# A change to a kernel

A Trainium2 kernel in Tile for eight cores. Each change is traced through the code before it is run; then its result is given, and at the end why.

## The inputs

From the reference program:

~~~python
kernel_name = 'mk_prb_d1_jaxref_r4_321df6'
_drawn_inputs = setup_float32
def setup_float32(seed: int=0):
    np.random.seed(seed)
    _w = jnp.asarray
    def _L0_attn_setup():
        import jax, jax.numpy as jnp
        import numpy as np
        NUM_HEADS = 16
        ROPE_BASE = 10000.0
        def _rotate_half(x):
            half = x.shape[-1] // 2
            x1, x2 = (x[..., :half], x[..., half:])
            return jnp.concatenate((-x2, x1), axis=-1)
        def _rope_cos_sin(seq_len, dim, dtype):
            inv_freq = 1.0 / ROPE_BASE ** (jnp.arange(0, dim, 2, dtype=jnp.float32) / dim)
            t = jnp.arange(seq_len, dtype=jnp.float32)
            freqs = jnp.einsum('i,j->ij', t, inv_freq)
            emb = jnp.concatenate((freqs, freqs), axis=-1)
            return (emb.astype(dtype), None)
        key = jax.random.key(0)
        k1, k2, k3 = jax.random.split(key, 3)
        B, S, D = (4, 256, 512)
        return {'hidden_states': jax.random.normal(k1, (B, S, D), dtype=jnp.float32), 'w_qkv': jax.random.normal(k2, (3 * D, D), dtype=jnp.float32) * 0.02, 'b_qkv': jax.random.normal(k3, (3 * D,), dtype=jnp.float32) * 0.02}
    _L0_attn_in = _L0_attn_setup()
    def _L0_ffn_setup():
        import jax, jax.numpy as jnp
        import numpy as np
        GROUP_SIZE = 64
        def ternary_quant(w_fp32, g=GROUP_SIZE):
            w = w_fp32.astype(jnp.bfloat16)
            w_g = w.reshape(-1, g)
            scale = jnp.clip(jnp.mean(jnp.abs(w_g), axis=-1, keepdims=True), 1e-08, None)
            q = jnp.clip(jnp.round(w_g / scale), -1, 1)
            w_hat = (q * scale).reshape(w.shape)
            return w + jax.lax.stop_gradient(w_hat - w)
        def rms_norm(x):
            eps = jnp.finfo(x.dtype).eps.astype(jnp.float32)
            xf = x.astype(jnp.float32)
            inv = jax.lax.rsqrt(jnp.mean(xf * xf, axis=-1, keepdims=True) + eps)
            return (xf * inv).astype(x.dtype)
        key = jax.random.key(0)
        k1, k2, k3 = jax.random.split(key, 3)
        B, S, D = (2, 512, 512)
        H = 4 * D
        x = jax.random.normal(k1, (B, S, D), dtype=jnp.float32).astype(jnp.bfloat16)
        w_gate_up = jax.random.normal(k2, (2 * H, D), dtype=jnp.float32) * 0.02
        w_proj = jax.random.normal(k3, (D, H), dtype=jnp.float32) * 0.02
        return {'x': x, 'w_gate_up': w_gate_up, 'w_proj': w_proj}
    _L0_ffn_in = _L0_ffn_setup()
    _d = {'L0_attn_hidden_states': _L0_attn_in['hidden_states'], 'L0_attn_w_qkv': _L0_attn_in['w_qkv'], 'L0_attn_b_qkv': _L0_attn_in['b_qkv'], 'L0_ffn_w_gate_up': _L0_ffn_in['w_gate_up'], 'L0_ffn_w_proj': _L0_ffn_in['w_proj']}
    _x0 = _d['L0_attn_hidden_states']
    _d['L0_attn_hidden_states'] = jax.random.normal(jax.random.fold_in(jax.random.key(0), 1), (1, 4096, 512), dtype=_x0.dtype)
    del _x0
    return _d
def setup_float32(seed=0):
    import zlib
    import numpy as np
    out = dict(_drawn_inputs(seed))
    spreads = {}
    factors = {'L0_attn_w_qkv': 2.983, 'L0_attn_b_qkv': 3.284}
    for name, (base, spread) in spreads.items():
        noise = np.random.default_rng([zlib.crc32(name.encode()), seed]).standard_normal(out[name].shape)
        drawn = base * np.exp(spread * noise) if base else spread * noise
        out[name] = jnp.asarray(drawn.astype(out[name].dtype))
    for name, factor in factors.items():
        out[name] = (out[name] * factor).astype(out[name].dtype)
    return out
def setup_inputs():
    return {k: jnp.asarray(v).astype(jnp.bfloat16) for k, v in setup_float32(0).items()}
~~~

## The kernel

This version passes the check below. Parts that the changes do not touch are left out, as marked.

~~~python
import math
import numpy as np
import concourse.bass as bass
from concourse import mybir
F32 = mybir.dt.float32
BF = mybir.dt.bfloat16
I32 = mybir.dt.int32
ALU = mybir.AluOpType
ACT = mybir.ActivationFunctionType
AX = mybir.AxisListType
ENG = mybir.EngineType
GROUPS = [list(range(8))]
EIGHT = ("core_a", "core_b", "hbm")
S, D, HD = 4096, 512, 32
SCALE = 1.0 / math.sqrt(HD)
TOP = 86.0
PAIR_LIMIT = (TOP / SCALE) ** 2 * 0.97
VS = 2.0 ** -20
L_LOW, L_HIGH, L_FLOOR = VS * math.exp(-50.0), VS * math.exp(TOP - 0.5), 1e-32
MAGIC = 12582912.0
LN_EPS = 1e-5
RMS_EPS = float(np.finfo(np.float32).eps)
def input_shard_spec():
    return {
        "L0_attn_w_qkv": (EIGHT, None),
        "L0_attn_b_qkv": (EIGHT,),
        "L0_ffn_w_gate_up": (EIGHT, None),
        "L0_ffn_w_proj": (None, EIGHT),
    }
def rope_tables():
    inv = 1.0 / 10000.0 ** (np.arange(0, HD, 2, dtype=np.float32) / HD)
    ang = np.arange(S, dtype=np.float32)[None, :] * inv.astype(np.float32)[:, None]
    cos, sin = np.cos(ang), np.sin(ang)
    c = np.concatenate([cos, cos], 0)
    s = np.concatenate([-sin, sin], 0)
    return np.tile(c, (4, 1)).astype(np.float32), np.tile(s, (4, 1)).astype(np.float32)
def kernel(tc, ins, outs):
# ... lines 38 to 44 left out
    cos_d = nc.inline_tensor(cosn.astype(ml_dtypes.bfloat16), name="rope_cos")
    sin_d = nc.inline_tensor(sinn.astype(ml_dtypes.bfloat16), name="rope_sin")
    id_d = nc.inline_tensor(np.eye(128).astype(ml_dtypes.bfloat16), name="ident")
    bones_d = nc.inline_tensor(np.kron(np.eye(4), np.ones((32, 1))).astype(ml_dtypes.bfloat16), name="bones")
    PSUM = bass.MemoryType.PSUM
    with (
        tc.tile_pool(name="const", bufs=1) as cp,
        tc.tile_pool(name="work", bufs=2) as wk,
        tc.tile_pool(name="pp", bufs=6) as ppool,
        tc.tile_pool(name="psS", bufs=3, space=PSUM) as psS,
        tc.tile_pool(name="psV", bufs=1, space=PSUM) as psV,
        tc.tile_pool(name="psF", bufs=1, space=PSUM) as psF,
        tc.tile_pool(name="scratch", bufs=1, space=bass.MemoryType.DRAM) as dp,
    ):
        xT = [cp.tile([128, 8, 4, 128], BF, name=f"xT{i}") for i in range(4)]
        orecv = [xT[s // 2][:, 4 * (s % 2):4 * (s % 2) + 4].rearrange("p r k t -> p (r k t)").rearrange("p (r f) -> p r f", r=8)
                 for s in range(8)]
        wgu = cp.tile([128, 4, 8, 4, 128], BF, name="wgu")
        wp = cp.tile([128, 8, 2, 512], BF, name="wp")
        frecv = [cp.tile([128, 8, 64], BF, name=f"frecv{i}") for i in range(4)]
        fsend = [cp.tile([128, 8, 64], BF, name=f"fsend{i}") for i in range(4)]
        QK = cp.tile([128, S], BF, name="QK")
        KQ = cp.tile([128, S], BF, name="KQ")
        V = cp.tile([128, 32, 2, 33], BF, name="V")
        hT = cp.tile([128, 16, 512], BF, name="hT")
        xn, gu_raw, gu_q, guT = (hT[:, 4 * a:4 * a + 4, :] for a in range(4))
        mine = cp.tile([128, 4, 4, 128], BF, name="mine")
        xt = cp.tile([128, 4, 512], BF, name="xt")
        attn = cp.tile([128, 8, 256], BF, name="attn")
        qk_d = dp.tile([128, S], BF, name="qk_d")
        wp_raw = cp.tile([128, 4, 256], BF, name="wp_raw")
        wp_q = cp.tile([128, 4, 256], BF, name="wp_q")
        wpT = cp.tile([128, 2, 512], BF, name="wpT")
        ident = cp.tile([128, 128], BF, name="ident")
        bones = cp.tile([128, 4], BF, name="bones")
        wq_raw = cp.tile([128, 512], BF, name="wq_raw")
        wv_raw = cp.tile([64, 512], BF, name="wv_raw")
        wA = cp.tile([128, 4, 128], BF, name="wA")
        wV = cp.tile([128, 4, 64], BF, name="wV")
        bqk = cp.tile([128, 1], BF, name="bqk")
        bcol = cp.tile([128, 1], F32, name="bcol")
        bv = cp.tile([128, 64], BF, name="bv")
        bvs = cp.tile([128, 64], F32, name="bvs")
        mhalf = cp.tile([128, 4], F32, name="mhalf")
        cmask = cp.tile([128, 2, 128], F32, name="cmask")
        onesrow = cp.tile([1, 128], BF, name="onesrow")
        ones32 = cp.tile([128, 128], F32, name="ones32")
        ssacc = cp.tile([128, 512], F32, name="ssacc")
        rr = cp.tile([128, 4], F32, name="rr")
        rstd = cp.tile([128, 4], F32, name="rstd")
        kp = cp.tile([1, 2], F32, name="kp")
        run = cp.tile([1, 1], F32, name="run")
        lall = cp.tile([128, 64], F32, name="lall")
        gfin = cp.tile([128, 1], F32, name="gfin")
        cnt = cp.tile([128, 1], I32, name="cnt")
        order = tc.manual_schedule()
        order.__enter__()
        pid = nc.sync.partition_id()
        nc.gpsimd.memset(mhalf[:], -0.5)
        x4 = x[0].rearrange("(i t) c -> t i c", i=4)
        nc.sync.dma_start(out=xt[:, 0, :], in_=x4[bass.ds(pid * 128, 128), 0, :])
        nc.sync.dma_start(out=xt[:, 1:4, :], in_=x4[bass.ds(pid * 128, 128), 1:4, :])
        nc.scalar.dma_start(out=ident[:], in_=id_d[:, :])
        wsrc = wqkv[:, :].rearrange("(h t d) c -> t h d c", h=2, t=3)
# ... lines 109 to 111 left out
        cs = [None] * 8
        def load_cs(j):
            cs[j] = wk.tile([128, 2, 512], BF, name="cs", bufs=4)
            nc.sync.dma_start(out=cs[j][:, 0, :], in_=cos_d[:, 512 * j:512 * j + 512])
            nc.sync.dma_start(out=cs[j][:, 1, :], in_=sin_d[:, 512 * j:512 * j + 512])
        with nc.allow_non_contiguous_dma(reason="bias columns"):
            bsrc = bqkv[:].rearrange("(h t d) -> t h d", h=2, t=3)
            for t in range(2):
                nc.gpsimd.dma_start(out=bqk[64 * t:64 * t + 64, :], in_=bsrc[t].unsqueeze(2))
            nc.gpsimd.dma_start(out=bv[:].rearrange("p (h d) -> p h d", h=2), in_=bsrc[2].partition_broadcast(128))
        nc.sync.dma_start(out=gu_raw[:], in_=wgu_in[:, :].rearrange("(m p) c -> p m c", p=128))
        load_cs(0)
        load_cs(1)
        nc.sync.dma_start(out=bones[:], in_=bones_d[:, :])
        nc.sync.dma_start(out=wp_raw[:], in_=wp_in[:, :].rearrange("(m p) c -> p m c", p=128))
        load_cs(2)
        load_cs(3)
        warm = cp.tile([1, 1], F32, name="warm")
        nc.vector.memset(warm[:], 0.0)
        nc.scalar.activation(warm[:], warm[:], ACT.Exp)
        nc.vector.memset(onesrow[:], 1.0)
        nc.vector.memset(ones32[:], 1.0)
        nc.vector.memset(kp[:], 0.0)
        nc.vector.memset(run[:], 0.0)
        nc.vector.memset(gfin[:], 1.0)
        coll = tc.collective(
            replica_groups=GROUPS, sems=21,
            shared_outs=[*(t[:] for t in xT), wgu[:], wp[:], *(t[:] for t in frecv)])
        with coll as cc:
            def gather(sem, dst, src, dst_tile):
                inc = cc.remote_dma_broadcast_einops(dst, src, remote_sem=cc.sems[sem], repeat="R p f -> S p R f")
                cc.wait_inc(cc.sems[sem], inc, acquire=[dst_tile])
            tq = psS.tile([128, 4, 128], BF, name="tq", tag="S")
            for kd in range(4):
                nc.tensor.transpose(tq[:, kd, :], wq_raw[:, 128 * kd:128 * kd + 128], ident[:])
            tv = psS.tile([128, 4, 64], BF, name="tv", tag="S")
            for kd in range(4):
# ... lines 149 to 152 left out
            def ln_stats(i):
                st = wk.tile([128, 6], F32, name="st")
                mv = wk.tile([128, 2], F32, name="mv", bufs=4)
                nc.vector.bn_stats(st[:], xt[:, i, :])
                nc.vector.bn_aggr(mv[:], st[:])
                nc.vector.tensor_scalar(mv[:, 1:2], mv[:, 1:2], LN_EPS, None, op0=ALU.add)
                nc.gpsimd.tensor_tensor(rstd[:, i:i + 1], mv[:, 1:2], mhalf[:, 0:1], op=ALU.pow)
                mvs.append(mv)
            def ln_apply(i):
                nc.vector.tensor_scalar(xn[:, i, :], xt[:, i, :], mvs[i][:, 0:1], rstd[:, i:i + 1],
                                        op0=ALU.subtract, op1=ALU.mult)
                tp = psS.tile([128, 4, 128], BF, name="tp", tag="S")
                for kd in range(4):
                    nc.tensor.transpose(tp[:, kd, :], xn[:, i, 128 * kd:128 * kd + 128], ident[:])
                nc.scalar.copy(mine[:, i, :, :], tp[:])
            def send_x(i):
                gather(i, xT[i][:].rearrange("p r k t -> p r (k t)"), mine[:, i, :, :].rearrange("p k t -> p (k t)"), xT[i][:])
            quant = {}
            def quant_a(key, raw, qt, n):
                g = n // 64
                src = raw.rearrange("p (g e) -> p g e", e=64)
                sc = cp.tile([128, g], F32, name=f"sc{key}")
                scb = cp.tile([128, g], BF, name=f"scb{key}")
                inv = cp.tile([128, g], F32, name=f"inv{key}")
                nc.vector.tensor_reduce(sc[:], src, axis=AX.X, op=ALU.add, apply_absolute_value=True)
                nc.vector.tensor_scalar(scb[:], sc[:], 1.0 / 64, 1e-8, op0=ALU.mult, op1=ALU.max)
                nc.vector.reciprocal(inv[:], scb[:])
                q = qt.rearrange("p (g e) -> p g e", e=64)
                nc.gpsimd.tensor_tensor(q, src, inv[:].unsqueeze(2).to_broadcast([128, g, 64]), op=ALU.mult)
                quant[key] = (qt, q, scb, g)
            def quant_b(key):
                qt, q, scb, g = quant[key]
                nc.vector.tensor_scalar(qt, qt, MAGIC, MAGIC, op0=ALU.add, op1=ALU.subtract)
                nc.vector.tensor_scalar(qt, qt, 1.0, -1.0, op0=ALU.min, op1=ALU.max)
                nc.gpsimd.tensor_tensor(q, q, scb[:].unsqueeze(2).to_broadcast([128, g, 64]), op=ALU.mult)
            def gu_send(m):
                tw = psF.tile([128, 4, 128], BF, name="tw", tag="F")
                for kd in range(4):
                    nc.tensor.transpose(tw[:, kd, :], gu_q[:, m, 128 * kd:128 * kd + 128], ident[:])
                dst = guT[:, m, :].rearrange("p (k t) -> p k t", k=4)
                nc.scalar.copy(dst, tw[:])
                gather(4 + m, wgu[:, m].rearrange("p r k t -> p r (k t)"), guT[:, m, :], wgu[:, m])
            def wp_send():
                for hb in range(2):
                    tw = psF.tile([128, 4, 128], BF, name="tw", tag="F")
                    for m in range(4):
                        nc.tensor.transpose(tw[:, m, :], wp_q[:, m, 128 * hb:128 * hb + 128], ident[:])
                    nc.vector.tensor_copy(wpT[:, hb, :], tw[:].rearrange("p m t -> p (m t)"))
                gather(8, wp[:].rearrange("p r k t -> p r (k t)"), wpT[:].rearrange("p k t -> p (k t)"), wp[:])
            raws, qbs, sqs, mxs = {}, {}, {}, {}
            def qk_mm(j, pool, tag):
                i, r0 = j // 2, 4 * (j % 2)
                ps = pool.tile([128, 512], F32, name="ps", tag=tag)
                for kd in range(4):
                    nc.tensor.matmul(ps[:], wA[:, kd, :], xT[i][:, r0:r0 + 4, kd, :], start=kd == 0, stop=kd == 3)
                qb = wk.tile([128, 512], BF, name="qb", bufs=3)
                sq = wk.tile([128, 512], BF, name="sq")
                if j < 2:
                    nc.scalar.activation(qb[:], ps[:], ACT.Identity, bias=bcol[:, 0:1])
                    nc.scalar.activation(sq[:], ps[:], ACT.Square, bias=bcol[:, 0:1])
                else:
                    nc.vector.tensor_scalar(qb[:], ps[:], bcol[:, 0:1], None, op0=ALU.add)
                    nc.gpsimd.tensor_tensor(sq[:], qb[:], qb[:], op=ALU.mult)
                qbs[j], sqs[j] = qb, sq
            def rope(j, between=()):
                between = list(between)
                def fill():
                    if between:
                        between.pop(0)()
                qb = qbs[j]
                sh = wk.tile([128, 512], BF, name="sh")
                t1 = wk.tile([128, 512], BF, name="t1")
                if j % 2 == 0:
                    raws[j // 2] = wk.tile([128, 1024], BF, name="raw")
                raw = raws[j // 2][:, 512 * (j % 2):512 * (j % 2) + 512]
                nc.gpsimd.tensor_tensor(t1[:], qb[:], cs[j][:, 0, :], op=ALU.mult)
                nc.vector.stream_shuffle(sh[:], qb[:], [(a + 16) % 32 for a in range(32)])
                fill()
                nc.vector.tensor_tensor(sh[:], sh[:], cs[j][:, 1, :], op=ALU.mult)
                fill()
                nc.vector.tensor_tensor(raw, t1[:], sh[:], op=ALU.add)
                while between:
                    fill()
                if j + 4 < 8:
                    load_cs(j + 4)
                nc.sync.dma_start(out=qk_d[:, 512 * j:512 * j + 512], in_=raw)
            def swap(sl, eng=None):
                if eng is nc.scalar:
                    nc.scalar.copy(KQ[0:64, sl], QK[64:128, sl])
                    nc.scalar.copy(KQ[64:128, sl], QK[0:64, sl])
                else:
                    nc.vector.tensor_copy(KQ[0:64, sl], QK[64:128, sl])
                    nc.vector.tensor_copy(KQ[64:128, sl], QK[0:64, sl])
            def v_chunk(i, pool, tag):
                ps = pool.tile([128, 8, 64], F32, name="ps", tag=tag)
                for r in range(8):
                    for kd in range(4):
                        nc.tensor.matmul(ps[:, r, :], xT[i][:, r, kd, :], wV[:, kd, :], start=kd == 0, stop=kd == 3)
                nc.vector.tensor_tensor(
                    V[:, 8 * i:8 * i + 8, :, 0:32], ps[:].rearrange("p r (h d) -> p r h d", h=2),
                    bvs[:].rearrange("p (h d) -> p h d", h=2).unsqueeze(1).to_broadcast([128, 8, 2, 32]), op=ALU.add)
            gates = {}
            def norm1(j):
                ps = psF.tile([4, 512], F32, name="ps", tag="F")
                nc.tensor.matmul(ps[:], bones[:], sqs[j][:], start=True, stop=True)
                if j % 2 == 0:
                    mxs[j // 2] = wk.tile([4, 2, 4], BF, name="mx")
                nc.vector.tensor_reduce(mxs[j // 2][:, j % 2, :], ps[:].rearrange("p (b t) -> p b t", b=4), axis=AX.X, op=ALU.max)
            def norm2_ops(i):
                ps = psF.tile([1, 4, 8], F32, name="ps", tag="F")
                q = wk.tile([1, 2, 8], F32, name="row")
                k1, k2, k3, k4 = (wk.tile([1, 2, 9], F32, name=f"kp{a}") for a in range(4))
                pr = wk.tile([1, 2, 8], F32, name="pr")
                rm = wk.tile([1, 1], F32, name="rm")
                gt = wk.tile([1, 1], BF, name="gt")
                gates[i] = gt
                def shift(dst, src, n):
                    def f():
                        nc.vector.tensor_copy(dst[:, :, 0:n], src[:, :, 0:n])
                        nc.vector.tensor_tensor(dst[:, :, n:9], src[:, :, n:9], src[:, :, 0:9 - n], op=ALU.max)
                    return f
                def start():
                    for g in range(4):
                        nc.tensor.matmul(ps[:, g, :], ident[0:4, g:g + 1], mxs[i][:].rearrange("p c b -> p (c b)"), start=True, stop=True)
                    nc.vector.tensor_copy(k1[:, :, 1:9], ps[:, 2:4, :])
                    nc.vector.tensor_copy(k1[:, :, 0], kp[:])
                    nc.vector.tensor_copy(q[:], ps[:, 0:2, :])
                def last():
                    nc.vector.tensor_copy(kp[:], k1[:, :, 8])
                    nc.vector.tensor_tensor(run[:], run[:], rm[:], op=ALU.max)
                    nc.vector.tensor_scalar(gt[:], run[:], PAIR_LIMIT, None, op0=ALU.is_le)
                def prod():
                    nc.vector.tensor_tensor(pr[:], q[:], k1[:, :, 0:8], op=ALU.mult)
                    nc.vector.tensor_reduce(rm[:], pr[:].rearrange("p h b -> p (h b)"), axis=AX.X, op=ALU.max)
                return [start, shift(k2, k1, 1), shift(k3, k2, 2), shift(k4, k3, 4), shift(k1, k4, 8), prod, last]
            def norm2(i):
                for f in norm2_ops(i):
                    f()
            gbs = {}
            def norm3(i):
                ps = psF.tile([128, 1], F32, name="ps", tag="F")
                nc.tensor.matmul(ps[:], onesrow[:], gates[i][:], start=True, stop=True)
                gb = wk.tile([128, 1], F32, name="gb")
                nc.vector.tensor_copy(gb[:], ps[:])
                gbs[i] = gb
            def gate_qk(i, c0, c1, eng=None):
                sl = slice(1024 * i + c0, 1024 * i + c1)
                nc.vector.tensor_scalar(QK[:, sl], raws[i][:, c0:c1], gbs[i][:], None, op0=ALU.mult)
                swap(sl, eng)
            gates_m1 = {}
            def ffn_gate(k):
                m, r = k // 4, k % 4
                ps = psF.tile([128, 512], F32, name="ps", tag="F")
                for kd in range(4):
                    nc.tensor.matmul(ps[:], wgu[:, m, r, kd, :], mine[:, :, kd, :], start=kd == 0, stop=kd == 3)
                gc = wk.tile([128, 512], F32, name="gc")
                nc.vector.tensor_copy(gc[:], ps[:])
                gates_m1[k] = gc
            def ffn_act(k):
                gc = gates_m1[k]
                th = wk.tile([128, 512], F32, name="th")
                nc.scalar.activation(th[:], gc[:], ACT.Tanh, scale=0.5)
                m1 = wk.tile([128, 512], F32, name="m1")
                nc.vector.scalar_tensor_tensor(m1[:], th[:], 1.0, gc[:], op0=ALU.add, op1=ALU.mult)
                gates_m1[k] = m1
            def ffn_up(k):
                m, r = k // 4, k % 4
                hi = 4 * r + m
                ps = psF.tile([128, 512], F32, name="ps", tag="F")
                for kd in range(4):
                    nc.tensor.matmul(ps[:], wgu[:, m, 4 + r, kd, :], mine[:, :, kd, :], start=kd == 0, stop=kd == 3)
                nc.vector.scalar_tensor_tensor(hT[:, hi, :], gates_m1[k][:], 0.5, ps[:], op0=ALU.mult, op1=ALU.mult)
                if k == 0:
                    nc.gpsimd.tensor_tensor(ssacc[:], hT[:, hi, :], hT[:, hi, :], op=ALU.mult)
                else:
                    hsq = wk.tile([128, 512], F32, name="hsq")
                    nc.gpsimd.tensor_tensor(hsq[:], hT[:, hi, :], hT[:, hi, :], op=ALU.mult)
                    nc.gpsimd.tensor_tensor(ssacc[:], ssacc[:], hsq[:], op=ALU.add)
            def ffn_ss():
                ps = psF.tile([128, 4], F32, name="ps", tag="F")
                for tt in range(4):
                    nc.tensor.matmul(ps[:, tt:tt + 1], ssacc[:, 128 * tt:128 * tt + 128], ones32[:, 0:1], start=True, stop=True)
                ssm = wk.tile([128, 4], F32, name="ssm")
                nc.vector.tensor_scalar(ssm[:], ps[:], 1.0 / 2048, RMS_EPS, op0=ALU.mult, op1=ALU.add)
                nc.gpsimd.tensor_tensor(rr[:], ssm[:], mhalf[:], op=ALU.pow)
            proj_ps = {}
            def ffn_proj(tt, part):
                if part == 0:
                    proj_ps[tt] = psF.tile([128, 512], F32, name="ps", tag="F")
                ps = proj_ps[tt]
                for m in range(4 * part, 4 * part + 4):
                    nc.tensor.matmul(ps[:], hT[:, m, 128 * tt:128 * tt + 128], wp[:, m // 2, m % 2, :], start=m == 0, stop=m == 15)
                if part == 3:
                    nc.vector.scalar_tensor_tensor(fsend[tt][:], ps[:].rearrange("p (s f) -> p s f", s=8), rr[:, tt:tt + 1],
                                                   xt[:, tt, :].rearrange("p (s f) -> p s f", s=8), op0=ALU.mult, op1=ALU.add)
                    inc = cc.remote_dma_broadcast_einops(frecv[tt][:], fsend[tt][:], remote_sem=cc.sems[9 + tt], rearrange="R p S f -> S p R f")
                    cc.wait_inc(cc.sems[9 + tt], inc, acquire=[frecv[tt][:]])
# ... lines 350 to 356 left out
            def segs(u):
                s, kind, kb = u
                if kind in ("full", "A"):
                    return [(kb, 0, 0)]
                if kind == "B":
                    return [(kb, 1, 0), (kb + 2, 3, 384)]
                return [(kb, 2, 0)]
            def scores(ns, after_first=None):
                tiles = {}
                for n in ns:
                    u = units[n]
                    s = u[0]
                    g = 64 * (n % 2)
                    kt, qt = (KQ, QK) if g == 0 else (QK, KQ)
                    ps = psS.tile([128, 2, 512], F32, name="sc", tag="S")
                    tiles[n] = ps
                    for h in range(2):
                        p0 = g + 32 * h
                        for kb, qb, col in segs(u):
                            w = 128 * (4 - qb)
                            nc.tensor.matmul(ps[:, h, col:col + w], kt[p0:p0 + 32, 128 * kb:128 * kb + 128],
                                             qt[p0:p0 + 32, 512 * s + 128 * qb:512 * s + 512],
                                             start=True, stop=True, tile_position=(p0, 0))
                for n in ns:
                    u = units[n]
                    ps = tiles[n]
                    if u[1] != "full":
                        for kb, qb, col in segs(u):
                            blk = ps[:, :, col:col + 128]
                            nc.vector.scalar_tensor_tensor(blk, blk, TOP / SCALE, cmask[:], op0=ALU.min, op1=ALU.add)
                    P = ppool.tile([128, 2, 512], BF, name="P")
                    w = 256 if u[1] == "C" else 512
                    nc.scalar.activation(P[:, :, 0:w], ps[:, :, 0:w], ACT.Exp, scale=SCALE)
                    probs[n] = P
                    if after_first is not None:
                        after_first()
                        after_first = None
            acc = {}
            def pv(n):
                u = units[n]
                s = u[0]
                P = probs.pop(n)
                first = s not in acc
                if first:
                    acc[s] = psV.tile([128, 4, 2, 33], F32, name="acc")
                a = acc[s]
                done = n == last[s]
                for kb, qb0, col in segs(u):
                    for h in range(2):
                        for qb in range(qb0, 4):
                            c = col + 128 * (qb - qb0)
                            nc.tensor.matmul(a[:, qb, h, :], P[:, h, c:c + 128], V[:, kb, h, :],
                                             start=first, stop=(done and h == 1 and qb == 3), skip_group_check=True)
                            first = False
                if s == 7 and u[1] == "C":
                    nc.vector.tensor_copy(lall[:, 56:64].rearrange("p (q h) -> p q h", q=4), a[:, :, :, 32])
                if done:
                    av = wk.tile([128, 4, 2, 33], F32, name="av")
                    nc.vector.tensor_copy(av[:], a[:])
                    l = av[:, :, :, 32]
                    if s < 7:
                        nc.vector.tensor_copy(lall[:, 8 * s:8 * s + 8].rearrange("p (q h) -> p q h", q=4), l)
                    rl = wk.tile([128, 4, 2, 1], F32, name="rl")
                    nc.vector.tensor_scalar(rl[:, :, :, 0], l, L_FLOOR, None, op0=ALU.max)
                    nc.vector.reciprocal(rl[:], rl[:])
                    if s == 7:
                        nc.vector.tensor_scalar(rl[:], rl[:], gfin[:], None, op0=ALU.mult)
                    nc.vector.tensor_tensor(attn[:, s, :].rearrange("p (q h d) -> p q h d", q=4, h=2), av[:, :, :, 0:32],
                                            rl[:].to_broadcast([128, 4, 2, 32]), op=ALU.mult)
            def flag():
                lm = wk.tile([128, 2], F32, name="lm")
# ... lines 428 to 431 left out
                nv = wk.tile([1, 1], F32, name="nv")
                nc.vector.tensor_scalar(nv[:], run[:], PAIR_LIMIT, None, op0=ALU.is_gt)
                ps = psF.tile([128, 1], F32, name="ps", tag="F")
# ... lines 435 to 439 left out
            def safe_path():
# ... lines 441 to 444 left out
                P = flat[:, 8192:12288]
                PT = flat[:, 12288:16384].rearrange("p (k t) -> p k t", k=32)
# ... lines 447 to 451 left out
                qidx = wk.tile([128, 4], F32, name="qidx", bufs=1)
# ... lines 453 to 455 left out
                with tc.For_i(0, 32, 1) as qb:
                    for h in range(2):
                        p0 = 32 * h
                        for c in range(4):
                            ps = psS.tile([128, 2, 512], F32, name="sc", tag="S")
# ... lines 461 to 466 left out
                        mxr = wk.tile([128, 1], F32, name="mxr")
# ... lines 468 to 470 left out
                        for c in range(4):
                            tp = psS.tile([128, 8, 128], BF, name="tp", tag="S")
# ... lines 473 to 475 left out
                        o = psF.tile([128, 33], F32, name="o", tag="F")
                        for k in range(32):
                            nc.tensor.matmul(o[:], PT[:, k, :], V[:, k, h, :], start=k == 0, stop=k == 31)
                        rl = wk.tile([128, 1], F32, name="rlf")
                        nc.vector.reciprocal(rl[:], o[:, 32:33])
                        nc.vector.tensor_scalar(av_[:, bass.ds(qb * 64 + p0, 32)], o[:, 0:32], rl[:], None, op0=ALU.mult)
                    nc.vector.tensor_scalar(qidx[:], qidx[:], 128.0, None, op0=ALU.add)
                nc.vector.tensor_tensor(frecv[3][:, 4:8, :], frecv[3][:, 4:8, :], attn[:, 7, :].rearrange("p (q f) -> p q f", q=4), op=ALU.add)
            def finish(s):
                i, r0 = s // 2, 4 * (s % 2)
                fin = wk.tile([128, 256], BF, name="fin", bufs=5)
                nc.vector.tensor_tensor(fin[:].rearrange("p (q f) -> p q f", q=4), attn[:, s, :].rearrange("p (q f) -> p q f", q=4),
                                        frecv[i][:, r0:r0 + 4, :], op=ALU.add)
                gather(12 + 1 + s, orecv[s], fin[:], orecv[s])
            def store(s):
                with nc.allow_non_contiguous_dma(reason="128-byte runs"):
                    for qb in range(4):
                        r = 512 * s + 128 * qb
                        nc.sync.dma_start(out=out[0, r:r + 128, :].rearrange("p (r f) -> p r f", r=8),
                                          in_=orecv[s][:, :, 64 * qb:64 * qb + 64])
            scratch = psS.tile([128, 512], F32, name="scratch", tag="S")
            ln_stats(0)
            ln_stats(1)
            ln_apply(0)
            ln_stats(2)
            ln_apply(1)
            ln_stats(3)
            ln_apply(2)
            send_x(0)
            ln_apply(3)
            send_x(1)
            nc.vector.tensor_copy(bcol[:], bqk[:])
            nc.vector.tensor_scalar(bvs[:], bv[:], VS, None, op0=ALU.mult)
            def qa_(m):
                quant_a(f"g{m}", gu_raw[:, m, :], gu_q[:, m, :], 512)
            qa_(0)
            send_x(2)
            qa_(1)
            send_x(3)
            quant_b("g0")
            qa_(2)
            quant_b("g1")
            qa_(3)
            gu_send(0)
            quant_b("g2")
            gu_send(1)
            quant_b("g3")
            gu_send(2)
            for _ in range(8):
                nc.tensor.matmul(scratch[:], ident[:], mine[:, 0, :, :], start=True, stop=True)
            nc.gpsimd.memset(V[:, :, :, 32:33], VS)
            nc.gpsimd.memset(cmask[:], 0.0)
            nc.gpsimd.affine_select(out=cmask[:], in_=cmask[:], pattern=[[0, 2], [1, 128]], compare_op=ALU.is_ge,
                                    fill=-1.0e5, base=0, channel_multiplier=-1)
            qk_mm(0, psS, "S")
            qk_mm(1, psS, "S")
            norm1(0)
            norm1(1)
            rope(0)
            rope(1, norm2_ops(0))
            norm3(0)
            gate_qk(0, 0, 512)
            v_chunk(0, psS, "S")
            scores([0, 1])
            gate_qk(0, 512, 1024)
            scores([2])
            gu_send(3)
            pv(0)
            pv(1)
            main = {}
            aux = {}
            seq = []
            def do_qk(j):
                def f():
                    qk_mm(j, psF, "F")
                    rope(j)
                return ("qk", j, f)
            for tok in (["q2", "q3", "v1"] + ["f"] * 3 + ["q4", "q5", "v2"] + ["f"] * 7 + ["q6", "q7", "v3"] + ["f"] * 6 + ["ss"]
                        + ["p0", "p1", "p2", "p3"]):
                if tok[0] == "q":
                    seq.append(do_qk(int(tok[1])))
                elif tok[0] == "v":
                    seq.append(("v", int(tok[1]), lambda i=int(tok[1]): v_chunk(i, psF, "F")))
                elif tok == "f":
                    k = sum(1 for e in seq if e[0] == "gate")
                    seq.append(("gate", k, lambda k=k: ffn_gate(k)))
                    seq.append(("up", k, lambda k=k: ffn_up(k)))
                elif tok == "ss":
                    seq.append(("ss", 0, ffn_ss))
                else:
                    for part in range(4):
                        seq.append(("p", 0, lambda tt=int(tok[1]), part=part: ffn_proj(tt, part)))
            first_b = 0
            for a, (kind, j, f) in enumerate(seq):
                b = first_b + a
                main[b] = (kind, j, f)
                if kind == "qk" and j % 2:
                    i = j // 2
                    late = 0 if j == 3 else 1
                    aux.setdefault(b + late, []).append(lambda j=j: norm1(j - 1))
                    aux.setdefault(b + 1 + late, []).append(lambda j=j: norm1(j))
                    aux.setdefault(b + 2 + late, []).append(lambda i=i: norm2(i))
                    aux.setdefault(b + (2 if j == 3 else 4), []).append(lambda i=i: norm3(i))
                    aux.setdefault(b + (2 if j == 3 else 4), []).append(lambda i=i: gate_qk(i, 0, 512))
                    aux.setdefault(b + (2 if j == 3 else 4), []).append(lambda i=i: gate_qk(i, 512, 1024))
            aux.setdefault(6, []).append(lambda: quant_a("p", wp_raw[:].rearrange("p m c -> p (m c)"), wp_q[:].rearrange("p m c -> p (m c)"), 1024))
            aux.setdefault(9, []).append(lambda: quant_b("p"))
            aux.setdefault(12, []).append(wp_send)
            end_main = first_b + len(seq)
            main[0][2]()
            pairs = [[2 * a + 1, 2 * a + 2] for a in range(1, (n_units + 1) // 2)]
            pairs = [[n for n in p if n < n_units] for p in pairs]
            queue = [2]
            checked = False
            sent = 0
            stored = 0
            pend_act = None
            flag_b = None
            for b, ns in enumerate(pairs, start=1):
                if pend_act is not None:
                    scores(ns, lambda k=pend_act: ffn_act(k))
                    pend_act = None
                else:
                    scores(ns)
                for f in aux.get(b, []):
                    f()
                for n in queue:
# ... lines 603 to 634 left out
~~~

## The check

Each version is built for the chip and then run in the instruction-level simulator with its race detector on. The run must end, and the outputs must be finite and agree with the reference within bounds. A version can fail by a data race, a semaphore race, a deadlock, NaN or inf, wrong values, a read of memory that it has not written, or a refusal by the build. The simulator fills memory that was never written with NaN and refuses most reads of bytes that still belong to an earlier tile. Tile gives a tile its slot at its first write; tiles of one tag take their slots in the order in which the code first writes them, while other ready work may be reordered; a deadlock over slots is found when the kernel is built. The race detector takes semaphore waits and drains, with what follows from them, as order. Queue order serves between TensorE's matmuls and transposes, except in the row-tile case below; on another engine it does not order a compute instruction's write after an earlier compute instruction's read, whatever the distance. It also counts as data races, when nothing orders them, two engines on one PSUM bank and 32-partition quadrant, reads included; two matmuls from different row tiles of one tiling mode into one bank and quadrant; and two Pool instructions in which different Q7 cores both read or both write the same 16 partitions, the cores being counted from each operand's start partition. A wait on an engine's compute instruction covers its earlier compute instructions. Most reads of SBUF or PSUM bytes last written under another tensor's name are refused, padding included.

## Change 1, to the kernel above

~~~diff
--- before.py
+++ after.py
@@ -83,8 +83,8 @@
         wV = cp.tile([128, 4, 64], BF, name="wV")
         bqk = cp.tile([128, 1], BF, name="bqk")
         bcol = cp.tile([128, 1], F32, name="bcol")
-        bv = cp.tile([128, 64], BF, name="bv")
-        bvs = cp.tile([128, 64], F32, name="bvs")
+        bv = cp.tile([1, 64], BF, name="bv")
+        bvrow = cp.tile([1, 512], BF, name="bvrow")
         mhalf = cp.tile([128, 4], F32, name="mhalf")
         cmask = cp.tile([128, 2, 128], F32, name="cmask")
         onesrow = cp.tile([1, 128], BF, name="onesrow")
@@ -109,23 +109,21 @@
         for t in range(2):
             nc.scalar.dma_start(out=wq_raw[64 * t:64 * t + 64, :], in_=wsrc[t])
         nc.scalar.dma_start(out=wv_raw[:], in_=wsrc[2])
-        cs = [None] * 8
-        def load_cs(j):
-            cs[j] = wk.tile([128, 2, 512], BF, name="cs", bufs=4)
-            nc.sync.dma_start(out=cs[j][:, 0, :], in_=cos_d[:, 512 * j:512 * j + 512])
-            nc.sync.dma_start(out=cs[j][:, 1, :], in_=sin_d[:, 512 * j:512 * j + 512])
+        cs = [None] * 4
+        def load_cs(i):
+            cs[i] = wk.tile([128, 2, 1024], BF, name="cs")
+            nc.sync.dma_start(out=cs[i][:, 0, :], in_=cos_d[:, 1024 * i:1024 * i + 1024])
+            nc.sync.dma_start(out=cs[i][:, 1, :], in_=sin_d[:, 1024 * i:1024 * i + 1024])
         with nc.allow_non_contiguous_dma(reason="bias columns"):
             bsrc = bqkv[:].rearrange("(h t d) -> t h d", h=2, t=3)
             for t in range(2):
                 nc.gpsimd.dma_start(out=bqk[64 * t:64 * t + 64, :], in_=bsrc[t].unsqueeze(2))
-            nc.gpsimd.dma_start(out=bv[:].rearrange("p (h d) -> p h d", h=2), in_=bsrc[2].partition_broadcast(128))
+            nc.gpsimd.dma_start(out=bv[:].rearrange("p (h d) -> p h d", h=2), in_=bsrc[2].unsqueeze(0))
         nc.sync.dma_start(out=gu_raw[:], in_=wgu_in[:, :].rearrange("(m p) c -> p m c", p=128))
         load_cs(0)
         load_cs(1)
         nc.sync.dma_start(out=bones[:], in_=bones_d[:, :])
         nc.sync.dma_start(out=wp_raw[:], in_=wp_in[:, :].rearrange("(m p) c -> p m c", p=128))
-        load_cs(2)
-        load_cs(3)
         warm = cp.tile([1, 1], F32, name="warm")
         nc.vector.memset(warm[:], 0.0)
         nc.scalar.activation(warm[:], warm[:], ACT.Exp)
@@ -199,62 +197,60 @@
                         nc.tensor.transpose(tw[:, m, :], wp_q[:, m, 128 * hb:128 * hb + 128], ident[:])
                     nc.vector.tensor_copy(wpT[:, hb, :], tw[:].rearrange("p m t -> p (m t)"))
                 gather(8, wp[:].rearrange("p r k t -> p r (k t)"), wpT[:].rearrange("p k t -> p (k t)"), wp[:])
-            raws, qbs, sqs, mxs = {}, {}, {}, {}
-            def qk_mm(j, pool, tag):
+            raws, qbs, sqs, mxs, shs, t1s, qks = {}, {}, {}, {}, {}, {}, {}
+            def qk_mm(j, pool, tag, on_act=False):
                 i, r0 = j // 2, 4 * (j % 2)
+                if j % 2 == 0:
+                    qbs[i] = wk.tile([128, 1024], BF, name="qb")
+                    sqs[i] = wk.tile([128, 1024], BF, name="sq", bufs=1)
+                    shs[i] = wk.tile([128, 1024], BF, name="sh", bufs=1)
+                    t1s[i] = wk.tile([128, 1024], BF, name="t1", bufs=1)
+                    raws[i] = wk.tile([128, 1024], BF, name="raw")
+                c = slice(512 * (j % 2), 512 * (j % 2) + 512)
                 ps = pool.tile([128, 512], F32, name="ps", tag=tag)
                 for kd in range(4):
                     nc.tensor.matmul(ps[:], wA[:, kd, :], xT[i][:, r0:r0 + 4, kd, :], start=kd == 0, stop=kd == 3)
-                qb = wk.tile([128, 512], BF, name="qb", bufs=3)
-                sq = wk.tile([128, 512], BF, name="sq")
-                if j < 2:
-                    nc.scalar.activation(qb[:], ps[:], ACT.Identity, bias=bcol[:, 0:1])
-                    nc.scalar.activation(sq[:], ps[:], ACT.Square, bias=bcol[:, 0:1])
+                if on_act:
+                    nc.scalar.activation(qbs[i][:, c], ps[:], ACT.Identity, bias=bcol[:, 0:1])
+                    nc.scalar.activation(sqs[i][:, c], ps[:], ACT.Square, bias=bcol[:, 0:1])
                 else:
-                    nc.vector.tensor_scalar(qb[:], ps[:], bcol[:, 0:1], None, op0=ALU.add)
-                    nc.gpsimd.tensor_tensor(sq[:], qb[:], qb[:], op=ALU.mult)
-                qbs[j], sqs[j] = qb, sq
-            def rope(j, between=()):
-                between = list(between)
-                def fill():
-                    if between:
-                        between.pop(0)()
-                qb = qbs[j]
-                sh = wk.tile([128, 512], BF, name="sh")
-                t1 = wk.tile([128, 512], BF, name="t1")
-                if j % 2 == 0:
-                    raws[j // 2] = wk.tile([128, 1024], BF, name="raw")
-                raw = raws[j // 2][:, 512 * (j % 2):512 * (j % 2) + 512]
-                nc.gpsimd.tensor_tensor(t1[:], qb[:], cs[j][:, 0, :], op=ALU.mult)
-                nc.vector.stream_shuffle(sh[:], qb[:], [(a + 16) % 32 for a in range(32)])
-                fill()
-                nc.vector.tensor_tensor(sh[:], sh[:], cs[j][:, 1, :], op=ALU.mult)
-                fill()
-                nc.vector.tensor_tensor(raw, t1[:], sh[:], op=ALU.add)
-                while between:
-                    fill()
-                if j + 4 < 8:
-                    load_cs(j + 4)
-                nc.sync.dma_start(out=qk_d[:, 512 * j:512 * j + 512], in_=raw)
-            def swap(sl, eng=None):
+                    nc.vector.tensor_scalar(qbs[i][:, c], ps[:], bcol[:, 0:1], None, op0=ALU.add)
+            def square(i, c0, c1):
+                nc.gpsimd.tensor_tensor(sqs[i][:, c0:c1], qbs[i][:, c0:c1], qbs[i][:, c0:c1], op=ALU.mult)
+            def rope_cos(i, c0, c1, eng):
+                eng.tensor_tensor(t1s[i][:, c0:c1], qbs[i][:, c0:c1], cs[i][:, 0, c0:c1], op=ALU.mult)
+            def rope_sh(i, c0, c1):
+                nc.vector.stream_shuffle(shs[i][:, c0:c1], qbs[i][:, c0:c1], [(a + 16) % 32 for a in range(32)])
+            def rope_sin(i, c0, c1):
+                nc.vector.tensor_tensor(shs[i][:, c0:c1], shs[i][:, c0:c1], cs[i][:, 1, c0:c1], op=ALU.mult)
+            def rope_add(i, c0, c1):
+                nc.vector.tensor_tensor(raws[i][:, c0:c1], t1s[i][:, c0:c1], shs[i][:, c0:c1], op=ALU.add)
+                if c1 == 1024:
+                    if i + 2 < 4:
+                        load_cs(i + 2)
+                    nc.sync.dma_start(out=qk_d[:, 1024 * i:1024 * i + 1024], in_=raws[i][:])
+            def swap(sl, eng):
                 if eng is nc.scalar:
                     nc.scalar.copy(KQ[0:64, sl], QK[64:128, sl])
                     nc.scalar.copy(KQ[64:128, sl], QK[0:64, sl])
                 else:
-                    nc.vector.tensor_copy(KQ[0:64, sl], QK[64:128, sl])
-                    nc.vector.tensor_copy(KQ[64:128, sl], QK[0:64, sl])
-            def v_chunk(i, pool, tag):
+                    eng.tensor_copy(KQ[0:64, sl], QK[64:128, sl])
+                    eng.tensor_copy(KQ[64:128, sl], QK[0:64, sl])
+            def v_chunk(i, pool, tag, on_act=False):
                 ps = pool.tile([128, 8, 64], F32, name="ps", tag=tag)
+                nc.tensor.matmul(ps[:].rearrange("p r f -> p (r f)"), onesrow[:], bvrow[:], start=True, stop=False, skip_group_check=True)
                 for r in range(8):
                     for kd in range(4):
-                        nc.tensor.matmul(ps[:, r, :], xT[i][:, r, kd, :], wV[:, kd, :], start=kd == 0, stop=kd == 3)
-                nc.vector.tensor_tensor(
-                    V[:, 8 * i:8 * i + 8, :, 0:32], ps[:].rearrange("p r (h d) -> p r h d", h=2),
-                    bvs[:].rearrange("p (h d) -> p h d", h=2).unsqueeze(1).to_broadcast([128, 8, 2, 32]), op=ALU.add)
+                        nc.tensor.matmul(ps[:, r, :], xT[i][:, r, kd, :], wV[:, kd, :], start=False, stop=kd == 3, skip_group_check=True)
+                dst, src = V[:, 8 * i:8 * i + 8, :, 0:32], ps[:].rearrange("p r (h d) -> p r h d", h=2)
+                if on_act:
+                    nc.scalar.copy(dst, src)
+                else:
+                    nc.vector.tensor_copy(dst, src)
             gates = {}
             def norm1(j):
                 ps = psF.tile([4, 512], F32, name="ps", tag="F")
-                nc.tensor.matmul(ps[:], bones[:], sqs[j][:], start=True, stop=True)
+                nc.tensor.matmul(ps[:], bones[:], sqs[j // 2][:, 512 * (j % 2):512 * (j % 2) + 512], start=True, stop=True)
                 if j % 2 == 0:
                     mxs[j // 2] = wk.tile([4, 2, 4], BF, name="mx")
                 nc.vector.tensor_reduce(mxs[j // 2][:, j % 2, :], ps[:].rearrange("p (b t) -> p b t", b=4), axis=AX.X, op=ALU.max)
@@ -295,7 +291,7 @@
                 gb = wk.tile([128, 1], F32, name="gb")
                 nc.vector.tensor_copy(gb[:], ps[:])
                 gbs[i] = gb
-            def gate_qk(i, c0, c1, eng=None):
+            def gate_qk(i, c0, c1, eng):
                 sl = slice(1024 * i + c0, 1024 * i + c1)
                 nc.vector.tensor_scalar(QK[:, sl], raws[i][:, c0:c1], gbs[i][:], None, op0=ALU.mult)
                 swap(sl, eng)
@@ -312,7 +308,7 @@
                 gc = gates_m1[k]
                 th = wk.tile([128, 512], F32, name="th")
                 nc.scalar.activation(th[:], gc[:], ACT.Tanh, scale=0.5)
-                m1 = wk.tile([128, 512], F32, name="m1")
+                m1 = th
                 nc.vector.scalar_tensor_tensor(m1[:], th[:], 1.0, gc[:], op0=ALU.add, op1=ALU.mult)
                 gates_m1[k] = m1
             def ffn_up(k):
@@ -494,66 +490,110 @@
                         nc.sync.dma_start(out=out[0, r:r + 128, :].rearrange("p (r f) -> p r f", r=8),
                                           in_=orecv[s][:, :, 64 * qb:64 * qb + 64])
             scratch = psS.tile([128, 512], F32, name="scratch", tag="S")
+            def qa_(m):
+                quant_a(f"g{m}", gu_raw[:, m, :], gu_q[:, m, :], 512)
             ln_stats(0)
+            ln_apply(0)
             ln_stats(1)
-            ln_apply(0)
+            send_x(0)
             ln_stats(2)
             ln_apply(1)
+            send_x(1)
             ln_stats(3)
             ln_apply(2)
-            send_x(0)
+            nc.vector.tensor_copy(bcol[:], bqk[:])
+            nc.vector.tensor_scalar(bvrow[:].rearrange("p (r f) -> p r f", r=8), bv[:].unsqueeze(1).to_broadcast([1, 8, 64]), VS, None, op0=ALU.mult)
             ln_apply(3)
-            send_x(1)
-            nc.vector.tensor_copy(bcol[:], bqk[:])
-            nc.vector.tensor_scalar(bvs[:], bv[:], VS, None, op0=ALU.mult)
-            def qa_(m):
-                quant_a(f"g{m}", gu_raw[:, m, :], gu_q[:, m, :], 512)
-            qa_(0)
             send_x(2)
-            qa_(1)
-            send_x(3)
-            quant_b("g0")
-            qa_(2)
-            quant_b("g1")
-            qa_(3)
-            gu_send(0)
-            quant_b("g2")
-            gu_send(1)
-            quant_b("g3")
-            gu_send(2)
             for _ in range(8):
                 nc.tensor.matmul(scratch[:], ident[:], mine[:, 0, :, :], start=True, stop=True)
+            send_x(3)
             nc.gpsimd.memset(V[:, :, :, 32:33], VS)
             nc.gpsimd.memset(cmask[:], 0.0)
             nc.gpsimd.affine_select(out=cmask[:], in_=cmask[:], pattern=[[0, 2], [1, 128]], compare_op=ALU.is_ge,
                                     fill=-1.0e5, base=0, channel_multiplier=-1)
-            qk_mm(0, psS, "S")
-            qk_mm(1, psS, "S")
+            qa_(0)
+            qk_mm(0, psS, "S", True)
+            qk_mm(1, psS, "S", True)
+            rope_cos(0, 0, 512, nc.gpsimd)
             norm1(0)
             norm1(1)
-            rope(0)
-            rope(1, norm2_ops(0))
+            v_chunk(0, psS, "S", True)
+            rope_sh(0, 0, 512)
+            rope_sh(0, 512, 1024)
+            quant_b("g0")
+            rope_sin(0, 0, 512)
+            rope_cos(0, 512, 1024, nc.gpsimd)
+            rope_sin(0, 512, 1024)
+            rope_add(0, 0, 512)
+            ops = norm2_ops(0)
+            for f in ops[:2]:
+                f()
+            rope_add(0, 512, 1024)
+            for f in ops[2:]:
+                f()
+            gu_send(0)
             norm3(0)
-            gate_qk(0, 0, 512)
-            v_chunk(0, psS, "S")
+            gate_qk(0, 0, 512, nc.vector)
             scores([0, 1])
-            gate_qk(0, 512, 1024)
+            gate_qk(0, 512, 1024, nc.vector)
+            qk_mm(2, psF, "F")
             scores([2])
-            gu_send(3)
+            square(1, 0, 512)
+            qk_mm(3, psF, "F")
+            rope_sh(1, 0, 512)
+            rope_cos(1, 0, 512, nc.vector)
+            square(1, 512, 1024)
+            rope_sh(1, 512, 1024)
+            rope_cos(1, 512, 1024, nc.vector)
+            qa_(1)
+            norm1(2)
             pv(0)
             pv(1)
+            def step1():
+                v_chunk(1, psF, "F")
+                quant_b("g1")
+                rope_sin(1, 0, 1024)
+                qa_(2)
+            def step2():
+                rope_add(1, 0, 1024)
+                norm1(3)
+                quant_b("g2")
+                norm2(1)
+            def step3():
+                norm3(1)
+                gate_qk(1, 0, 512, nc.vector)
+                gate_qk(1, 512, 1024, nc.gpsimd)
+                gu_send(1)
+                qa_(3)
+            def step4():
+                quant_b("g3")
+                gu_send(2)
             main = {}
             aux = {}
             seq = []
-            def do_qk(j):
-                def f():
-                    qk_mm(j, psF, "F")
-                    rope(j)
-                return ("qk", j, f)
-            for tok in (["q2", "q3", "v1"] + ["f"] * 3 + ["q4", "q5", "v2"] + ["f"] * 7 + ["q6", "q7", "v3"] + ["f"] * 6 + ["ss"]
+            def qk_pair(i, part):
+                if part == 0:
+                    qk_mm(2 * i, psF, "F")
+                    square(i, 0, 512)
+                else:
+                    qk_mm(2 * i + 1, psF, "F")
+                    square(i, 512, 1024)
+                    rope_sh(i, 0, 1024)
+                    rope_cos(i, 0, 1024, nc.vector)
+            def gate_pair(i):
+                norm3(i)
+                gate_qk(i, 0, 1024, nc.gpsimd)
+            aux[1] = [step1]
+            aux[2] = [step2]
+            aux[3] = [step3]
+            aux[4] = [step4]
+            aux[5] = [lambda: gu_send(3)]
+            for tok in (["f"] * 3 + ["q4", "q5", "v2"] + ["f"] * 7 + ["q6", "q7", "v3"] + ["f"] * 6 + ["ss"]
                         + ["p0", "p1", "p2", "p3"]):
                 if tok[0] == "q":
-                    seq.append(do_qk(int(tok[1])))
+                    j = int(tok[1])
+                    seq.append(("qk", j, lambda j=j: qk_pair(j // 2, j % 2)))
                 elif tok[0] == "v":
                     seq.append(("v", int(tok[1]), lambda i=int(tok[1]): v_chunk(i, psF, "F")))
                 elif tok == "f":
@@ -565,24 +605,22 @@
                 else:
                     for part in range(4):
                         seq.append(("p", 0, lambda tt=int(tok[1]), part=part: ffn_proj(tt, part)))
-            first_b = 0
+            first_b = 3
             for a, (kind, j, f) in enumerate(seq):
                 b = first_b + a
                 main[b] = (kind, j, f)
                 if kind == "qk" and j % 2:
                     i = j // 2
-                    late = 0 if j == 3 else 1
-                    aux.setdefault(b + late, []).append(lambda j=j: norm1(j - 1))
-                    aux.setdefault(b + 1 + late, []).append(lambda j=j: norm1(j))
-                    aux.setdefault(b + 2 + late, []).append(lambda i=i: norm2(i))
-                    aux.setdefault(b + (2 if j == 3 else 4), []).append(lambda i=i: norm3(i))
-                    aux.setdefault(b + (2 if j == 3 else 4), []).append(lambda i=i: gate_qk(i, 0, 512))
-                    aux.setdefault(b + (2 if j == 3 else 4), []).append(lambda i=i: gate_qk(i, 512, 1024))
-            aux.setdefault(6, []).append(lambda: quant_a("p", wp_raw[:].rearrange("p m c -> p (m c)"), wp_q[:].rearrange("p m c -> p (m c)"), 1024))
-            aux.setdefault(9, []).append(lambda: quant_b("p"))
-            aux.setdefault(12, []).append(wp_send)
+                    aux.setdefault(b + 1, []).append(lambda i=i: rope_sin(i, 0, 1024))
+                    aux.setdefault(b + 1, []).append(lambda j=j: norm1(j - 1))
+                    aux.setdefault(b + 2, []).append(lambda i=i: rope_add(i, 0, 1024))
+                    aux.setdefault(b + 2, []).append(lambda j=j: norm1(j))
+                    aux.setdefault(b + 3, []).append(lambda i=i: norm2(i))
+                    aux.setdefault(b + 4, []).append(lambda i=i: gate_pair(i))
+            aux.setdefault(7, []).append(lambda: quant_a("p", wp_raw[:].rearrange("p m c -> p (m c)"), wp_q[:].rearrange("p m c -> p (m c)"), 1024))
+            aux.setdefault(10, []).append(lambda: quant_b("p"))
+            aux.setdefault(13, []).append(wp_send)
             end_main = first_b + len(seq)
-            main[0][2]()
             pairs = [[2 * a + 1, 2 * a + 2] for a in range(1, (n_units + 1) // 2)]
             pairs = [[n for n in p if n < n_units] for p in pairs]
             queue = [2]
~~~

### Trace

1. The diff in order.
 - `bv` shrinks to [1,64]; `bvs` becomes `bvrow` [1,512] BF.
 - `cs` goes from eight [128,2,512] tiles (bufs=4) to four [128,2,1024] (pool default 2); `bv` loads one row.
 - `qk_mm` allocates pair tiles: `qb` and `raw` (2 slots), `sq`, `sh`, `t1` (1 slot). `rope` is split into `rope_cos`, `rope_sh`, `rope_sin`, `rope_add`, and `square` is taken out of `qk_mm`.
 - `swap` takes any engine, so Pool is now possible.
 - `v_chunk` adds its bias by a K=1 matmul and may evacuate on ScalarE.
 - `norm1` slices the pair's `sq`; `gate_qk` requires an engine.
 - `ffn_act` sets `m1 = th`.
 - The prologue is reordered; `step1` to `step4`, `qk_pair`, `gate_pair` and new `aux` slots appear; `first_b = 3`.

2. Bias row. `bsrc[2].unsqueeze(0)` is [1,2,32], matching `bv` viewed as [1,2,32]. The VectorE `tensor_scalar` broadcasts it to [1,8,64] and multiplies by VS = 2^-20, exact in bf16 at this scale. It writes all 512 columns before `v_chunk(0)`. Column 64r+32h+d is the order of `ps[:, r, :]`. The bytes are written under the right name.

3. Does the bias survive accumulation? The first matmul has `start=True` over 512 fp32, one full bank, all 128 partitions. The next 32 have `start=False`. The Trainium skill says a matmul without `first_mm` adds where the bit is set, and the bias matmul set every column's bit. For r=0, r=4 and r=7 the sum is bias plus four products. K=1 and K=128 are not two row tiles of one mode. Values hold.

4. `cs` slots. `load_cs(0)` and `load_cs(1)` take both. `load_cs(2)` is called in `rope_add(0, 512, 1024)`, after both `rope_cos(0,...)` and both `rope_sin(0,...)` in program order. `load_cs(3)` follows `rope_add(1, 0, 1024)` likewise. No slot cycle.

5. One-slot tiles. `sqs[1]` is first written by `square(1, 0, 512)`, after `norm1(0)` and `norm1(1)`; `norm1(3)` in `step2` is its last read, and `sqs[2]` starts at b=9. `shs[1]` and `t1s[1]` begin after `rope_add(0, 512, 1024)`. For i=2: q4 at b=9, q5 at b=10, sin at 11, add at 12. For i=3: q6 at 26, q7 at 27, add at 29. Every previous user is emitted earlier.

6. Is Q/K ready in time? Assuming units run by s with 4s full plus A, B, C (the list is left out), s=2 starts at n=10, in pair b=4, and `step3` gates pair 1 at b=3. s=4 starts at n=36, b=17; `gate_pair(2)` runs at b=14. s=6 starts at n=78, b=38; `gate_pair(3)` runs at b=31. V chunks come at b=1, 11 and 28. All precede.

7. FFN weights. `gu_send(0)` comes before the loop, `gu_send(1)` at b=3, `gu_send(2)` at 4, `gu_send(3)` at 5. `ffn_gate(0)` is at b=3 and `ffn_gate(4)` after b=12. `hT` aliases: `ffn_up(1)` writes index 4, which is `gu_raw[0]`, consumed by `qa_(0)`; index 7 (`gu_raw[3]`) is written at k=13, long after `qa_(3)`. `m1 = th` is an in-place elementwise op on two slots, as `m1` had. Space falls: `m1` frees 4 KiB, while `qb` and `bvrow` add about 2 KiB.

8. PSUM tag F has one slot. `norm2_ops(0)` first writes its `ps` in `start`, whose copies are its last reads, before `gu_send(0)` writes `tw`. `qk_mm(2)` and `qk_mm(3)` are each read by one VectorE add. No cycle over the slot.

9. Pool copies. `gate_qk(1, 512, 1024, nc.gpsimd)` issues
 `eng.tensor_copy(KQ[0:64, sl], QK[64:128, sl])`
 `eng.tensor_copy(KQ[64:128, sl], QK[0:64, sl])`.
 Operands are SBUF, so the engine may touch them. Which cores serve them? By the check's count, an operand starting at partition 64 has core 0 on 64-79, core 1 on 80-95, up to core 3 on 112-127. So in the first copy core 0 reads 64-79; in the second core 0 writes 64-79. Between these two copies no group is read or written by two cores: reads are 64-127 then 0-63, writes 0-63 then 64-127.

10. Does that meet a neighbour with another count? Just ahead on Pool stands the last line of `quant_b("g2")` from `step2`: `nc.gpsimd.tensor_tensor(q, q, scb...)` over 128 partitions, where core 4 reads and writes 64-79. Core 4 of that multiply and core 0 of the first copy read the same 16 partitions; core 4 of the multiply and core 0 of the second copy write the same ones.

11. What orders them? The copy waits on the VectorE write of QK. That write follows `norm2(1)`, `norm3(1)` and the gate, none of which reads `gu_q[:, 2]`. The multiply's reader is `gu_send(2)` in `step4`, on TensorE, later. So the VectorE wait does not carry the multiply's completion. The Trainium skill states that consecutive Pool instructions are no barrier between Q7 cores: a core starts N+1 once its share of N is done. Tile's waits come from overlaps of accesses, and `gu_q` and QK/KQ share no bytes.

12. Behind the copies: `qa_(3)` issues a 128-partition Pool multiply into `gu_q[:, 3]`. It waits on VectorE's reciprocal, which does not wait for the copies. Core 4 writes 64-79 there against core 0 in the second copy. Again nothing printed orders the pair. `gate_pair(2)` at b=14 and `gate_pair(3)` at b=31 repeat the pattern against the 128-partition `hsq` and `ssacc` instructions. Previously every printed Pool compute operand started at partition 0, so the counts always agreed.

13. Is byte overlap needed for this count? The check names the 16 partitions, and counts two reads, which no byte hazard would. Taken so, steps 10 to 12 are conflicts. If only equal bytes counted, the copies would close: QK has no other printed Pool reader and KQ no other printed Pool writer.

14. Weighing. Bias accumulation, slots, readiness and aliases close. The open fault is the Pool swap from partition 64 beside 128-partition Pool instructions with no wait between, on every schedule; the first is in `step3`. The forecast is a data race, with remaining doubt about whether the detector needs common bytes.

Verdict before the run: it fails with a data race (chance of passing: 35 in 100).

### Result

The version passed the check.

## Why change 1 passed

A near version read memory that it had not written, or went out of bounds:

~~~text
concourse.bass_interp.WorkerFailure: Worker process crashed during simulation: 1 (exit code 1), 5 (exit code 1), 7 (exit code 1)
Worker 1 raised RuntimeError: Attempt to read data for sbuf tensor KQ_129 (id: 21) accessed memory that's uninitialized
(The other workers' errors are in this exception's `raised`, and on stderr.)
~~~

From that version to this one:

~~~diff
--- before.py
+++ after.py
@@ -590,5 +590,5 @@
             aux[4] = [step4]
             aux[5] = [lambda: gu_send(3)]
-            for tok in (["f"] * 5 + ["q4", "q5", "v2"] + ["f"] * 7 + ["q6", "q7", "v3"] + ["f"] * 4 + ["ss"]
+            for tok in (["f"] * 3 + ["q4", "q5", "v2"] + ["f"] * 7 + ["q6", "q7", "v3"] + ["f"] * 6 + ["ss"]
                         + ["p0", "p1", "p2", "p3"]):
                 if tok[0] == "q":
~~~

What the near version broke is the order of units and writes. The rule is the code's: under `tc.manual_schedule()`, `scores(ns)` runs before `aux.get(b, [])`, so the columns of `QK` and `KQ` for a row group must be written in an earlier trip.

Three "f" tokens give six entries from `first_b = 3`, so q4 sits at b=9, q5 at 10, and `aux.setdefault(b + 4, [])` puts `gate_pair(2)` at 14. If s holds 4s+3 units in order (the list is left out; the unit counts 3, 7, 11, 15 fit `scores([0, 1])`, `scores([2])` and `pairs`), s=4 begins at unit 36, in pair b=17. Columns 2048 to 3071 are ready.

With five, q5 moves to b=14 and `gate_pair(2)` to 18, one trip after b=17; even at 18 the scores precede it. The near message, an uninitialized read of `KQ`, fits. It does not name the instruction. Unit 36 has `g = 0`, so it takes its keys from `KQ` and its queries from `QK`: it reads unwritten `KQ` only if it is a diagonal unit, since a full unit would find its keys written and be refused over `QK`. Unit 37 takes its queries from `KQ`, one trip later. The order inside s=4 is not printed; either way its first unit is 36. `gate_pair(3)`, at 31 here and 35 there, precedes unit 78 at b=38 both ways, so only the first group of tokens decides.

The Pool swap raised no report. Whether added waits order it, the result does not say; the chip was not run.

The trace in hindsight. The forecast went wrong in step 11, and so in step 13, "Taken so, steps 10 to 12 are conflicts", and in step 14, which rest on it; that nothing printed orders the pairs was not refuted. Step 11 assumed "Tile's waits come from overlaps of accesses" is the whole of what Tile inserts, which was not established; step 13 took the wording on 16 partitions without requiring shared bytes, as the check states it.

Printed code showed what could be settled: `gu_q` (a view of `hT`), `QK` and `KQ` lie in separate tiles; apart from the swap itself, no printed Pool instruction reads `QK` or writes `KQ`, as step 13 noted before setting it aside. The passing version does contain the neighbours named; the run reports no race there.

Step 6 had the right place and the right numbers (14 against 17), but closed it in a line; two more tokens would have broken it. The other counts, including the space in step 7, recheck.

To carry over. When stages of a pipeline are moved between loop trips, compute for each row group the trip that writes its operands and the trip that first reads them, with the order inside one trip. Before forecasting a race between two Pool instructions with different core counts, establish that no wait, including one Tile adds, orders them.
